# A change to a kernel

A Trainium2 kernel in Tile for eight cores. Each change is traced through the code before it is run; then its result is given, and at the end why.

## The inputs

From the reference program:

~~~python
kernel_name = 'mk_seq_preln_d2_jaxref_r4_a160ed'
~~~

The reference program's inputs, by name, type and shape, before any split over the cores:

~~~text
L0_attn_x: bfloat16 [2, 2048, 256]
L0_attn_Wqkv: bfloat16 [768, 256]
L0_attn_Wproj: bfloat16 [256, 256]
L0_attn_bproj: bfloat16 [256]
L0_ffn_gate_w: bfloat16 [8, 256]
L0_ffn_w1: bfloat16 [8, 256, 256]
L0_ffn_w3: bfloat16 [8, 256, 256]
L0_ffn_w2: bfloat16 [8, 256, 256]
L1_attn_Wq: bfloat16 [256, 256]
L1_attn_Wk: bfloat16 [256, 256]
L1_attn_Wv: bfloat16 [256, 256]
L1_attn_Wo: bfloat16 [256, 256]
L1_ffn_centroid: bfloat16 [8, 256]
L1_ffn_Wg: bfloat16 [8, 256, 684]
L1_ffn_bg: bfloat16 [8, 684]
L1_ffn_W1: bfloat16 [8, 256, 684]
L1_ffn_b1: bfloat16 [8, 684]
L1_ffn_W2: bfloat16 [8, 684, 256]
L1_ffn_b2: bfloat16 [8, 256]
~~~

## The kernel

This version passes the check below. Parts that the changes do not touch are left out, as marked.

~~~python
import math
import ml_dtypes
import numpy as np
from concourse import mybir
BF = mybir.dt.bfloat16
F32 = mybir.dt.float32
U32 = mybir.dt.uint32
AF = mybir.ActivationFunctionType
OP = mybir.AluOpType
AX = mybir.AxisListType
ALL = [list(range(8))]
CORES = ("core_a", "core_b", "hbm")
def input_shard_spec():
    return {
        "L0_attn_x": (None, CORES, None),
        "L0_ffn_w1": (CORES, None, None),
        "L0_ffn_w3": (CORES, None, None),
        "L0_ffn_w2": (CORES, None, None),
        "L1_attn_Wq": (CORES, None),
        "L1_attn_Wk": (CORES, None),
        "L1_attn_Wv": (CORES, None),
        "L1_attn_Wo": (CORES, None),
    }
def _consts():
    r = np.arange(128)
    ident = np.eye(128)
    same = (r[:, None] // 16) == (r[None, :] // 16)
# ... lines 28 to 31 left out
    hi = np.where(lead, 0.0, 5.0)[:, None]
    xb = np.full((128, 1), 1.0 + 1e-6)
    par = (r // 16) % 2
    iota = np.tile(np.arange(8.0)[None, :], (128, 1))
    cf = np.concatenate(
        [mask8, -hi, hi, xb, (par == 0)[:, None], (par == 1)[:, None], iota,
         np.full((128, 4), -0.5), np.full((128, 4), 0.5), np.full((128, 4), math.e),
         np.eye(128)[:, :16], np.ones((128, 128)), ((r[:, None] // 16) % 4 == np.arange(4)[None, :]), lead[:, None] * -1.0, lead[:, None] * 1.0], 1)
    return cb.astype(ml_dtypes.bfloat16), cf.astype(np.float32)
def kernel(tc, ins, outs):
    nc = tc.nc
    V, S, G, T, Y = nc.vector, nc.scalar, nc.gpsimd, nc.tensor, nc.sync
# ... lines 44 to 48 left out
    with ExitStack() as es:
# ... lines 50 to 55 left out
        ET = mybir.EngineType
        es.enter_context(tc.manual_schedule(engines={ET.PE, ET.Activation, ET.DVE, ET.Pool}))
        rot = [0]
        def pm(shape, dt, name):
            rot[0] = (rot[0] + 1) % 3
            return px(shape, dt, name) if rot[0] == 2 else pg(shape, dt, name)
        def pg(shape, dt, name):
            return pp.tile(shape, dt, name=name, tag="gu", bufs=2)
        def px(shape, dt, name):
            return pp.tile(shape, dt, name=name, tag="x", bufs=1)
        def psc(shape, dt, name):
            return pp.tile(shape, dt, name=name, tag="sc", bufs=2)
        xin = l0.tile([128, 4, 256], BF, name="xin")
        Y.dma_start(out=xin[:], in_=ins["L0_attn_x"].rearrange("b (i p) d -> p (b i) d", p=128))
        cb = cp.tile([128, 264], BF, name="cb")
        S.dma_start(out=cb[:], in_=cb_d[:, :])
        rows = l0.tile([1, 256], BF, name="rows")
        S.dma_start(out=rows[:], in_=ins["L0_attn_bproj"][:].rearrange("(o d) -> o d", o=1))
        wl = l0.tile([128, 3, 2, 256], BF, name="wl")
        wqkv = l0.tile([128, 6, 256], BF, name="wqkv", tag="wqkv")
        cf = cp.tile([128, cf_np.shape[1]], F32, name="cf")
# ... lines 77 to 81 left out
        wa = l0.tile([128, 256], BF, name="wa")
        for m, nm in enumerate(("Wq", "Wk", "Wv", "Wo")):
            Y.dma_start(out=wa[32 * m:32 * m + 32, :], in_=ins["L1_attn_" + nm][:, :])
        wpr = l0.tile([128, 2, 256], BF, name="wpr")
        Y.dma_start(out=wpr[:], in_=ins["L0_attn_Wproj"].rearrange("(c p) d -> p c d", p=128))
        gc = cp.tile([16, 256], BF, name="gc")
        Y.dma_start(out=gc[0:8, :], in_=ins["L0_ffn_gate_w"][:, :])
        Y.dma_start(out=gc[8:16, :], in_=ins["L1_ffn_centroid"][:, :])
        brow = cp.tile([128, 128], BF, name="brow")
# ... lines 91 to 94 left out
        b2r = cp.tile([8, 256], BF, name="b2r")
# ... lines 96 to 106 left out
        onesb = cp.tile([1, 128], BF, name="onesb")
        V.memset(onesb[:], 1.0)
        vext = l0.tile([128, 4, 2, 129], BF, name="vext")
        V.memset(vext[:, :, :, 128:129], 1.0)
        vmes, kmes, kall, vall = [], [], [], []
        for b in range(2):
            vmes.append(cp.tile([128, 2, 16, 17], BF, name=f"vme{b}"))
            kmes.append([cp.tile([128, 256], BF, name=f"kme0{g}") for g in range(2)] if b == 0 else [cp.tile([128, 512], BF, name="kme1")])
            kall.append([cp.tile([128, 8, 256], BF, name=f"ka0{g}") for g in range(2)] if b == 0 else [cp.tile([128, 8, 512], BF, name="ka1")])
            vall.append(cp.tile([128, 8, 544], BF, name=f"va{b}"))
            V.memset(vmes[b][:, :, :, 16:17], 1.0)
        def keys(b, g):
            return kall[0][g][:] if b == 0 else kall[1][0][:].rearrange("p r (g t) -> p r g t", g=2)[:, :, g]
        wg = cp.tile([128, 2, 43 * 128], BF, name="wg")
        wu = cp.tile([128, 2, 43 * 128], BF, name="wu")
        def load_gu():
            for c in range(2):
                for w, nm in ((wg, "L1_ffn_Wg"), (wu, "L1_ffn_W1")):
                    for h in range(2):
                        Y.dma_start(out=w[:, c, h * 2736:(h + 1) * 2736].rearrange("p (e h) -> p e h", e=4),
                                    in_=ins[nm][4 * h:4 * h + 4, c * 128:(c + 1) * 128, :].rearrange("e p h -> p e h"))
# ... lines 128 to 130 left out
        x1 = cp.tile([128, 4, 256], F32, name="x1")
        x2 = cp.tile([128, 4, 256], F32, name="x2")
        neglead, lead1 = cf[:, 181:182], cf[:, 182:183]
        EPS = 1e-6
        def ln(src, n, tag):
            st = sp.tile([128, n, 6], F32, name="st", tag="st" + tag)
            mv = sp.tile([128, n, 2], F32, name="mv", tag="mv" + tag)
            for t in range(n):
                V.bn_stats(st[:, t], src(t))
            for t in range(n):
                V.bn_aggr(mv[:, t], st[:, t])
            rs = sp.tile([128, n], F32, name="rs", tag="rs" + tag)
            ve = sp.tile([128, n], F32, name="ve", tag="ve" + tag)
            V.tensor_scalar(ve[:], mv[:, :, 1], 1e-5, None, op0=OP.add)
            G.tensor_tensor(rs[:], ve[:], eneg[:, :n], op=OP.pow)
            return mv, rs
        def pw(src, n, tag):
            o = sp.tile([128, n], F32, name="pw", tag="pw" + tag)
            G.tensor_tensor(o[:], src, epos[:, :n], op=OP.pow)
            return o
        def top2(lg, tag):
            m8 = sp.tile([128, 8], F32, name="m8", tag="m8" + tag)
            i8 = sp.tile([128, 8], U32, name="i8", tag="i8" + tag)
            f8 = sp.tile([128, 2], F32, name="f8", tag="f8" + tag)
            V.max(m8[:], lg)
            V.max_index(i8[:], m8[:], lg)
            V.tensor_copy(f8[:], i8[:, 0:2])
            return m8, f8
        def weights(dst, f8, th, half):
            w01 = sp.tile([128, 2], F32, name="w01", tag="w01")
            V.tensor_scalar(w01[:, 0:1], th[:], 0.5 * half, 0.5 * half, op0=OP.mult, op1=OP.add)
            V.tensor_scalar(w01[:, 1:2], th[:], -0.5 * half, 0.5 * half, op0=OP.mult, op1=OP.add)
            t1 = sp.tile([128, 8], F32, name="t1", tag="t1")
            t2 = sp.tile([128, 8], F32, name="t2", tag="t2")
            V.tensor_scalar(t1[:], iota8, f8[:, 0:1], w01[:, 0:1], op0=OP.is_equal, op1=OP.mult)
            V.tensor_scalar(t2[:], iota8, f8[:, 1:2], w01[:, 1:2], op0=OP.is_equal, op1=OP.mult)
            V.tensor_add(dst, t1[:], t2[:])
        def bcast(dst, src):
            with tc.collective(replica_groups=ALL, shared_outs=[dst[:]], sems=1) as cc:
                (r0,) = cc.sems
                n = cc.remote_dma_broadcast_einops(dst[:], src, remote_sem=r0, repeat="R p f -> S p R f")
                cc.wait_inc(r0, n, acquire=[dst[:]])
        wqkvT = l0.tile([128, 2, 768], BF, name="wqkvT")
        xnTs = [l0.tile([128, 2, 256], BF, name=f"xnT{b}") for b in range(2)]
        wmA = l0.tile([128, 1024], BF, name="wmA")
        wmB = l0.tile([128, 768], BF, name="wmB")
        wallA = cp.tile([128, 8, 1024], BF, name="wallA", tag="wallA")
        wallB = cp.tile([128, 8, 768], BF, name="wallB", tag="wallB")
# ... lines 179 to 186 left out
        xn = l0.tile([128, 4, 256], BF, name="xn")
# ... lines 188 to 206 left out
        phk = l0.tile([128, 4, 256], BF, name="phk")
        kvss = [l0.tile([128, 2, 17], F32, name=f"kvs{b}") for b in range(2)]
        kvas = [l0.tile([128, 8, 34], F32, name=f"kva{b}") for b in range(2)]
# ... lines 210 to 218 left out
        def q_mm(b):
            qp = (psc if b else pm)([128, 2, 256], F32, "qp")
            qps.append(qp)
            for g in range(2):
                for c in range(2):
                    T.matmul(qp[:, g], wqkvT[:, c, g * 128:(g + 1) * 128], xnTs[b][:, c], start=(c == 0), stop=(c == 1))
        def key_exp(b):
            ek = l0.tile([128, 2, 256], BF, name="ek", bufs=2)
            S.activation(ek[:], kvps[b][:, :, 0:256], AF.Exp)
            S.copy(vext[:, 2 * b:2 * b + 2, :, 0:128], kvps[b][:, :, 256:512].rearrange("p i (g m) -> p i g m", g=2))
            return ek
        def key_min(ek):
            V.tensor_scalar(ek[:], ek[:], 1.0, None, op0=OP.min)
        def key_phi(b, ek):
            V.scalar_tensor_tensor(phk[:, 2 * b:2 * b + 2], kvps[b][:, :, 0:256], 0.0, ek[:], op0=OP.max, op1=OP.add)
        def sums_mm(b):
            kp = pm([128, 2, 129], F32, "kp")
            for g in range(2):
                for i in range(2):
                    T.matmul(kp[:, g], phk[:, 2 * b + i, g * 128:(g + 1) * 128], vext[:, 2 * b + i, g], start=(i == 0), stop=(i == 1))
            return kp
        def sums(b, kp):
            km = l0.tile([128, 2, 8, 16], BF, name="km", bufs=2)
            V.tensor_mul(km[:], kp[:, :, 0:128].rearrange("p g (h m) -> p g h m", h=8), mask8.unsqueeze(1).unsqueeze(3).to_broadcast([128, 2, 8, 16]))
            V.tensor_reduce(kvss[b][:, :, 0:16], km[:].rearrange("p g h m -> p g m h"), axis=AX.X, op=OP.add)
            V.tensor_copy(kvss[b][:, :, 16:17], kp[:, :, 128:129])
            bcast(kvas[b], kvss[b][:].rearrange("p a b -> p (a b)"))
        def q_exp(b):
            eq = l0.tile([128, 2, 256], BF, name="eq", tag=f"eq{b}")
            S.activation(eq[:], qps[b][:], AF.Exp)
            return eq
        def q_phi(b, eq):
            qT = l0.tile([128, 2, 256], BF, name=f"qT{b}")
            qTs.append(qT)
            V.tensor_scalar(eq[:], eq[:], 1.0, None, op0=OP.min)
            V.scalar_tensor_tensor(qT[:], qps[b][:], 0.0, eq[:], op0=OP.max, op1=OP.add)
        def kv_recv(b):
            kvr = l0.tile([128, 2, 17], F32, name="kvr", bufs=2)
            V.tensor_reduce(kvr[:].rearrange("p a b -> p (a b)"), kvas[b][:].rearrange("p r f -> p f r"), axis=AX.X, op=OP.add)
            kvbd = l0.tile([128, 2, 8, 17], BF, name="kvbd", bufs=2)
            V.tensor_mul(kvbd[:], kvr[:].unsqueeze(2).to_broadcast([128, 2, 8, 17]),
                         mask8.unsqueeze(1).unsqueeze(3).to_broadcast([128, 2, 8, 17]))
            kvbds.append(kvbd)
# ... lines 262 to 276 left out
        bbs = l0.tile([128, 256], BF, name="bbs")
# ... lines 278 to 290 left out
        wprT = l0.tile([128, 2, 256], BF, name="wprT")
# ... lines 292 to 296 left out
        gcT = cp.tile([128, 2, 16], BF, name="gcT")
# ... lines 298 to 301 left out
        def out0(b):
# ... lines 303 to 309 left out
            den = sp.tile([128, 2, 16], F32, name="den")
            V.tensor_scalar(den[:], o17[:, :, :, 16], 1e-6, None, op0=OP.add)
            V.reciprocal(den[:], den[:])
            oa = l0.tile([128, 2, 16, 16], BF, name="oa", bufs=2)
# ... lines 314 to 320 left out
            oT = l0.tile([128, 2, 2, 128], BF, name="oT", bufs=2)
# ... lines 322 to 329 left out
        we0 = cp.tile([128, 4, 8], F32, name="we0")
        x2Ts = {"late": False}
        def moe0_head(b):
# ... lines 333 to 335 left out
            for i in range(2):
                xm = wp.tile([128, 256], BF, name="xm", bufs=2)
# ... lines 338 to 340 left out
            x2T = wp.tile([128, 2, 256], BF, name="x2T", bufs=2)
# ... lines 342 to 348 left out
        def moe0_route(b):
# ... lines 350 to 356 left out
            m8 = sp.tile([128, 2, 8], F32, name="rm8")
            i8 = sp.tile([128, 2, 8], U32, name="ri8")
            f8 = sp.tile([128, 2, 2], F32, name="rf8")
            dif = sp.tile([128, 2], F32, name="rdif")
# ... lines 361 to 367 left out
            th = sp.tile([128, 2], F32, name="rth")
            S.activation(th[:], dif[:], AF.Tanh, scale=0.5)
            yield
            w = sp.tile([128, 2, 2], F32, name="rw")
            V.tensor_scalar(w[:, 0], th[:], 0.5 * half, 0.5 * half, op0=OP.mult, op1=OP.add)
            V.tensor_scalar(w[:, 1], th[:], -0.5 * half, 0.5 * half, op0=OP.mult, op1=OP.add)
            tk = sp.tile([128, 2, 2, 8], F32, name="rtk")
# ... lines 375 to 379 left out
        def moe0_gu(b, e, defer=False):
# ... lines 381 to 386 left out
            sg = l0.tile([128, 2, 256], BF, name="sg", bufs=2)
            S.activation(sg[:], gu[:, 0], AF.Silu)
            def product():
                hh = wp.tile([128, 2, 256], BF, name="hh", bufs=3)
                V.tensor_mul(hh[:], sg[:], gu[:, 1])
                return hh
            return product if defer else product()
        def moe0_dn(b, e, hh, alloc):
            dp = alloc([128, 2, 256], F32, "dp")
# ... lines 396 to 398 left out
            if alloc is not px and (b == 1 or e < 6):
                ys = l0.tile([128, 2, 256], BF, name="ys", bufs=2)
# ... lines 401 to 407 left out
        EARLY = 3
        lk = {"x": None, "g": None}
        def moe0_late(b):
            x2T = x2Ts[b]
            def dn(e, hh):
                lk["x"] = "A"
                dp = px([128, 2, 256], F32, "dp")
                for i in range(2):
                    for f in range(2):
                        T.matmul(dp[:, i], hh[:, f, i * 128:(i + 1) * 128], wallB[:, e, f * 256:(f + 1) * 256], start=(f == 0), stop=(f == 1))
                    yield 262
                lk["x"] = None
                for i in range(2):
                    t = 2 * b + i
                    V.scalar_tensor_tensor(x1[:, t], dp[:, i], we0[:, t, e:e + 1], x1[:, t], op0=OP.mult, op1=OP.add)
            prev = None
            for e in range(EARLY, 8):
                gu = []
                lk["g"] = "A"
                for k in range(2):
                    gp = pg([128, 2, 256], F32, "g0")
                    for f in range(2):
                        for c in range(2):
                            T.matmul(gp[:, f], wallA[:, e, k * 512 + c * 256 + f * 128:k * 512 + c * 256 + f * 128 + 128], x2T[:, c], start=(c == 0), stop=(c == 1))
                        if f == 0:
                            if k == 1:
                                th = wp.tile([128, 2, 256], BF, name="th0", bufs=2)
# ... lines 435 to 437 left out
                    if k == 1:
                        ga = wp.tile([128, 2, 256], BF, name="ga0", bufs=2)
                        V.scalar_tensor_tensor(ga[:], th[:], 1.0, gu[0][:], op0=OP.add, op1=OP.mult)
                        hh = wp.tile([128, 2, 256], BF, name="hh", bufs=3)
# ... lines 442 to 452 left out
        waT = cp.tile([128, 2, 4, 256], BF, name="waT")
        qpad = cp.tile([128, 2, 2, 4, 256], BF, name="qpad")
        qss = []
        qwait = [False]
        def prep(b):
            st = sp.tile([128, 2, 6], F32, name="pst")
            mv = sp.tile([128, 2, 2], F32, name="pmv")
# ... lines 460 to 463 left out
            rs = sp.tile([128, 2], F32, name="prs")
# ... lines 465 to 468 left out
            spt = wp.tile([128, 2, 256], F32, name="spt", bufs=1)
            ss = sp.tile([128, 2], F32, name="ss")
            sqj = wp.tile([128, 256], BF, name="sqj", bufs=1)
            for i in range(2):
                V.tensor_scalar(spt[:, i], x1[:, 2 * b + i], mv[:, i, 0:1], rs[:, i:i + 1], op0=OP.subtract, op1=OP.mult)
                V.tensor_scalar(spt[:, i], spt[:, i], -8.0, 8.0, op0=OP.max, op1=OP.min)
                if b == 0:
                    S.activation(sqj[:, 1:256], spt[:, i, 1:256], AF.Square, accum_out=ss[:, i:i + 1])
                else:
                    V.scalar_tensor_tensor(sqj[:, 1:256], spt[:, i, 1:256], 1.0, spt[:, i, 1:256], op0=OP.mult, op1=OP.mult, accum_out=ss[:, i:i + 1])
            yield
            rt3 = sp.tile([128, 3, 2], F32, name="rt3")
# ... lines 481 to 488 left out
            z = sp.tile([128, 2], F32, name="z")
            w_ = sp.tile([128, 2], F32, name="w_")
            V.tensor_scalar(z[:], rt3[:, 0], 1.0 + EPS, None, op0=OP.max)
            V.tensor_add(w_[:], z[:], rt3[:, 1])
            lnw = sp.tile([128, 2], F32, name="lnw")
            d0 = sp.tile([128, 2], F32, name="d0")
            dn = sp.tile([128, 2], F32, name="dn")
# ... lines 496 to 502 left out
            fv = sp.tile([128, 2], F32, name="fv")
            V.scalar_tensor_tensor(fv[:], lnw[:], 0.001, dn[:], op0=OP.max, op1=OP.mult)
            vb = wp.tile([128, 2, 256], BF, name="vb")
# ... lines 506 to 509 left out
            vT = wp.tile([128, 2, 256], BF, name="vT")
# ... lines 511 to 516 left out
            def projmm(which):
                pr = pm([128, 2, 256], F32, "pr")
                for g in range(2):
                    for c in range(2):
                        T.matmul(pr[:, g], waT[:, c, which, g * 128:(g + 1) * 128], vT[:, c], start=(c == 0), stop=(c == 1))
                return pr
            def proj(which, pr=None):
                cl = wp.tile([128, 2, 256], BF, name="cl", bufs=2)
                pr = pr or projmm(which)
                V.tensor_scalar(cl[:], pr[:], lo5, hi5, op0=OP.max, op1=OP.min)
                sq = wp.tile([128, 2, 256], BF, name="sq", bufs=2)
                V.tensor_mul(sq[:], cl[:], cl[:])
                return cl, sq
            def vproj():
                vp = pm([128, 2, 256], F32, "vp")
                for i in range(2):
                    for c in range(2):
                        T.matmul(vp[:, i], vT[:, c, i * 128:(i + 1) * 128], waT[:, c, 2], start=(c == 0), stop=(c == 1))
                return vp
            def vfin(vp, cpy):
                cpy(vmes[b][:, :, :, 0:16], vp[:].rearrange("p i (h m) -> p i h m", h=16))
                bcast(vall[b], vmes[b][:].rearrange("p a b c -> p (a b c)"))
            qs = wp.tile([128, 2, 256], BF, name="qs", bufs=2)
            qss.append(qs)
            if b == 0:
                def mm(dst, which, g):
                    for c in range(2):
                        T.matmul(dst, waT[:, c, which, g * 128:(g + 1) * 128], vT[:, c], start=(c == 0), stop=(c == 1))
                def clip(pr, shape, tags):
                    cl = wp.tile(shape, BF, name="clh", tag=tags[0], bufs=2)
                    V.tensor_scalar(cl[:], pr[:], lo5, hi5, op0=OP.max, op1=OP.min)
                    sq = wp.tile(shape, BF, name="sqh", tag=tags[1], bufs=2)
                    return cl, sq
                def lead(sq, shape, alloc, tag):
                    sm = alloc(shape, F32, "sm")
                    T.matmul(sm[:], bsum, sq[:], start=True, stop=True)
                    x0 = wp.tile(shape, BF, name="x0h", tag=tag, bufs=2)
                    S.activation(x0[:], sm[:], AF.Sqrt, bias=xb1)
                    return x0
                def kfin(g, x0, cl):
                    V.scalar_tensor_tensor(kmes[0][g][:], x0, neglead, cl, op0=OP.mult, op1=OP.add)
                    bcast(kall[0][g], kmes[0][g][:])
                def qfin(g, x0, cl):
                    V.scalar_tensor_tensor(qs[:, g], x0, lead1, cl, op0=OP.mult, op1=OP.add)
                    for p_ in range(4):
                        V.tensor_scalar(qpad[:, 0, g, p_], qs[:, g], par[p_], None, op0=OP.mult)
# ... lines 563 to 584 left out
            xe = wp.tile([128, 2, 2, 8, 16], BF, name="xe", bufs=1)
            V.memset(xe[:], 0.0)
            def roots(sq, sign):
# ... lines 588 to 593 left out
                sr = sp.tile([128, 32], F32, name="sr")
# ... lines 595 to 633 left out
        def drain(it):
            for _ in it:
                pass
        def chain(*its):
            for it in its:
                yield from it
        bcol = cp.tile([128, 2, 43], BF, name="bcol")
        bcolf = cp.tile([128, 2, 43], F32, name="bcolf")
        csqb = cp.tile([128, 8], F32, name="csqb")
        def late_consts():
# ... lines 644 to 652 left out
            csq = sp.tile([16, 1], F32, name="csq")
            cj = wp.tile([16, 256], BF, name="cj")
            V.scalar_tensor_tensor(cj[:], gc[:], 1.0, gc[:], op0=OP.mult, op1=OP.mult, accum_out=csq[:])
            cdg = sp.tile([16, 16], F32, name="cdg")
# ... lines 657 to 665 left out
        def idle(n):
            for _ in range(n):
                yield
        def wat_copies():
            wat = wallB[:, :, 512:768].rearrange("p r (c m e) -> p c m r e", c=2, m=4)
            for c in range(2):
                for m in range(4):
                    G.tensor_copy(waT[:, c, m].rearrange("p (r e) -> p r e", r=8), wat[:, c, m])
                yield
        o0, o1, h0 = out0(0), out0(1), moe0_head(0)
        h1 = moe0_head(1)
        kv_recv(0)
        next(o0)
        next(o0)
        q_phi(1, eq1)
        kv_recv(1)
        for it in (o0, o0, o1, h0, o1, h0, h0):
            next(it)
        drain(wat_copies())
        r0 = moe0_route(0)
# ... lines 686 to 688 left out
        for e in range(1, 8):
# ... lines 690 to 692 left out
            if e < 7:
                next(side, None)
        moe0_dn(0, 7, hp, pm)
        p0 = prep(0)
        f_, h_ = [], []
        for k, _ in enumerate(p0):
            if k == 0:
                next(side, None)
                next(side, None)
            if k == 4:
                drain(side)
# ... lines 704 to 707 left out
            if k in (8, 9):
                for e in ((0, 1) if k == 8 else (2,)):
                    moe0_dn(1, e, h_[e], psc if e == 2 else pm)
        e0.close()
        wqs = ExitStack()
        wq = wqs.enter_context(tc.sbuf_pool(name="work1", bufs=2, reuse_waits="tile"))
        wds = {}
        def load_wd():
            for h, es_ in enumerate(((0, 1, 3, 4), (2, 5, 6, 7))):
                n = sum(span[e][1] - span[e][0] + 1 for e in es_)
                wd = cp.tile([128, n, 256], BF, name=f"wd{h}", tag=("wallB", "wallA")[h])
# ... lines 719 to 742 left out
        def gate_gu():
            V.memset(wg[:, :, 5472:5504], 0.0)
            V.memset(wu[:, :, 5472:5504], 0.0)
            for w in (wg, wu):
                for c in range(2):
                    for h in range(2):
                        V.tensor_copy(w[0:1, c, h * 2736:h * 2736 + 1], vall[0][0:1, 0, 0:1])
            load_gu()
        cond = []
        def flag():
            mx = sp.tile([128, 5], F32, name="mx")
# ... lines 754 to 759 left out
            m2 = sp.tile([128, 2], F32, name="m2")
            V.tensor_reduce(m2[:, 0:1], mx[:, 0:3], axis=AX.X, op=OP.min)
            V.tensor_reduce(m2[:, 1:2], mx[:, 3:5], axis=AX.X, op=OP.max)
            fl = cp.tile([128, 8, 2], F32, name="fl")
# ... lines 764 to 766 left out
            fm = sp.tile([128, 2], BF, name="fm")
# ... lines 768 to 774 left out
            f2_ = sp.tile([1, 2], F32, name="f2_")
# ... lines 776 to 779 left out
            bad = cp.tile([1, 1], mybir.dt.int32, name="bad")
# ... lines 781 to 787 left out
        def emit_scores(s):
            blk, g, r, c = steps[s]
            b, i = blk // 2, blk % 2
            kk = keys(b, g)
            sc = psc([128, 2, 4, 128], F32, "scr")
            for j in range(2):
                T.matmul(sc[:, j], kk[64 * j:64 * j + 64, r, c * 128:(c + 1) * 128],
                         qpad[64 * j:64 * j + 64, b, g, :, i * 128:(i + 1) * 128], start=True, stop=True)
            scs[s] = sc
        def emit_exp(s):
            pt = wq.tile([128, 2, 4, 128], BF, name="pt", bufs=3 + 2)
            S.activation(pt[:].rearrange("p a b c -> p (a b c)"), scs.pop(s)[:].rearrange("p a b c -> p (a b c)"), AF.Exp, scale=0.25)
            pts[s] = pt
        def emit_av(s):
# ... lines 802 to 804 left out
            if first:
                avs[blk] = pp.tile([128, 16, 17], F32, name="av", tag="av", bufs=1)
# ... lines 807 to 814 left out
            if last:
                rec = sp.tile([128, 16], F32, name="rec")
                V.reciprocal(rec[:], av[:, :, 16])
                o_sb = wq.tile([128, 16, 16], BF, name="o_sb")
# ... lines 819 to 821 left out
        def pro(t, gap=1, last=False):
# ... lines 823 to 828 left out
            oT = wq.tile([128, 2, 128], BF, name="oT2", bufs=1)
# ... lines 830 to 835 left out
            o2s = wq.tile([128, 256], F32, name="o2s", bufs=1)
            V.tensor_copy(o2s[:], o2[:])
            junk = wq.tile([128, 256], F32, name="junk", bufs=1)
            n2 = sp.tile([128, 1], F32, name="n2")
# ... lines 840 to 842 left out
            ex = sp.tile([128, 1], F32, name="ex")
# ... lines 844 to 846 left out
            ri = sp.tile([128, 2], F32, name="ri")
# ... lines 848 to 851 left out
            sh = sp.tile([128, 1], F32, name="sh")
# ... lines 853 to 855 left out
            s2 = sp.tile([128, 1], F32, name="s2")
# ... lines 857 to 866 left out
            xm = wq.tile([128, 256], BF, name="xm2", bufs=1)
# ... lines 868 to 874 left out
            x3T = wq.tile([128, 2, 128], BF, name="x3T")
            V.tensor_copy(x3T[:], tp[:])
            x3h = x3T
            if not last:
                x3h = wq.tile([128, 2, 128], BF, name="x3h")
                V.tensor_scalar(x3h[:], tp[:], 0.5, None, op0=OP.mult)
            we = sp.tile([128, 8], F32, name="we1")
            info[t] = (x3h, x3T, we, 1.0 if last else 2.0)
            yield
            lp = px([128, 8], F32, "lp2")
# ... lines 885 to 887 left out
            xf = wq.tile([128, 256], F32, name="xf2", bufs=1)
            V.tensor_scalar(xf[:], x2[:, t], mv[:, 0, 0:1], rs[:, 0:1], op0=OP.subtract, op1=OP.mult)
            xsq = sp.tile([128, 1], F32, name="xsq")
            V.scalar_tensor_tensor(junk[:], xf[:], 1.0, xf[:], op0=OP.mult, op1=OP.mult, accum_out=xsq[:])
            d2 = sp.tile([128, 8], F32, name="d2")
# ... lines 893 to 898 left out
            dif = sp.tile([128, 1], F32, name="dif2")
            V.tensor_sub(dif[:], ds[:, 0:1], ds[:, 1:2])
            yield
            th = sp.tile([128, 1], F32, name="th")
# ... lines 903 to 905 left out
            web = sp.tile([128, 8], BF, name="web")
# ... lines 907 to 911 left out
            weT = sp.tile([8, 128], BF, name="weT")
# ... lines 913 to 919 left out
        def chunks(q):
            return range(4 * q, min(4 * q + 4, 43))
        def gmm(dst, w, q, xT, ks=(0, 1, 2, 3)):
            for k, j in enumerate(chunks(q)):
                if k not in ks:
                    continue
                for c in range(2):
                    T.matmul(dst[:, k], w[:, c, 128 * j:128 * j + 128], xT[:, c], start=(c == 0), stop=(c == 1))
        def pav(shape, dt, name):
            return pp.tile(shape, dt, name=name, tag="av", bufs=1)
        def down_mm(e, st, alloc):
            return [dp for _, dp in down_part(e, st, alloc)][-1]
        def down_part(e, st, alloc):
            dp = alloc([128, 256], F32, "dp1")
            wd, base = wds[e]
            j0, j1 = span[e]
            for j in range(j0, j1 + 1):
                T.matmul(dp[:], st[j // 4][:, j % 4], wd[:, base + j - j0], start=(j == j0), stop=(j == j1))
                if j == j0 + 2:
                    yield 393, dp
            yield 131 * (j1 - j0 - 2), dp
        def down_add(t, e, dp):
            we = info[t][2]
            if e == 7:
                yms[t] = wq.tile([128, 256], BF, name="ym")
            V.scalar_tensor_tensor(yms[t][:] if e == 7 else x2[:, t], dp[:], we[:, e:e + 1], x2[:, t], op0=OP.mult, op1=OP.add)
        yms = {}
        def store(t):
            ym = yms[t]
            ya = wq.tile([128, 8, 256], BF, name="ya", bufs=1)
            bcast(ya, ym[:])
            ob = out[t // 2].rearrange("(r i p) d -> i p r d", r=8, i=2)
            Y.dma_start(out=ob[t % 2], in_=ya[:])
        f2 = "p a b -> p (a b)"
        use_act = [False]
        def moe1(t):
            x3h, x3T, we, _ = info[t]
            raw, st = {}, {}
            def gate(q, mul):
                gb, th, ub = raw.pop(q)
                n = len(chunks(q))
                ga = wq.tile([128, 4, 128], BF, name="ga1")
                V.scalar_tensor_tensor(ga[:, :n].rearrange(f2), th[:, :n].rearrange(f2), 1.0, gb[:, :n].rearrange(f2), op0=OP.add, op1=OP.mult)
                hh = wq.tile([128, 4, 128], BF, name="hh1", bufs=6)
                mul(hh[:, :n], ga[:, :n], ub[:, :n])
                st[q] = hh
            for h in range(2 * last_q + 7):
                q = h // 2
                if q <= last_q:
                    n, j = len(chunks(q)), 4 * q
                if h % 2 == 0 and q - 1 in raw:
                    th = wq.tile([128, 4, 128], BF, name="th1")
                    m = len(chunks(q - 1))
                    S.activation(th[:, :m], raw[q - 1][0][:, :m], AF.Tanh)
                    raw[q - 1][1] = th
                if h % 2 == 0:
                    if use_act[0] and q <= last_q:
                        yield from moe1_tail(t, q, st, lambda: [gate(k, V.tensor_mul) for k in list(raw)], True)
                        return
                    if q <= last_q:
                        while lk["g"] is not None:
                            yield
                        lk["g"] = "M"
                        gp = pg([128, 4, 128], F32, "gp1")
                        gmm(gp, wg, q, x3h, (0, 1))
                        yield 264
                        gmm(gp, wg, q, x3h, (2, 3))
                        gb = wq.tile([128, 4, 128], BF, name="gb1")
                        lk["g"] = None
                        V.tensor_add(gb[:, :n], gp[:, :n], bcol[:, 0, j:j + n].unsqueeze(2).to_broadcast([128, n, 128]))
                        yield 132 * (n - 2)
                elif q <= last_q:
                    while lk["g"] is not None:
                        yield
                    lk["g"] = "M"
                    up = pg([128, 4, 128], F32, "up1")
                    gmm(up, wu, q, x3T, (0, 1))
                    yield 264
                    gmm(up, wu, q, x3T, (2, 3))
                    ub = wq.tile([128, 4, 128], BF, name="ub1")
                    lk["g"] = None
                    V.tensor_add(ub[:, :n], up[:, :n], bcol[:, 1, j:j + n].unsqueeze(2).to_broadcast([128, n, 128]))
                    raw[q] = [gb, None, ub]
                    yield 132 * (n - 2)
                if h % 2 and 1 <= q <= last_q + 1:
                    gate(q - 1, G.tensor_mul)
                for e in range(8):
                    if 2 * need[e] + 6 == h:
                        while lk["x"] is not None:
                            yield
                        lk["x"] = "M"
                        for c, dp in down_part(e, st, px):
                            yield c
                        down_add(t, e, dp)
                        lk["x"] = None
                yield
            store(t)
            yield
        rot3 = [0]
        swap = [False]
        entered = [False]
        full = [0]
        held, adds, keeps = [], [], [1]
        def flush(keep=0):
            while adds:
                down_add(*adds.pop(0))
            while len(held) > keep:
                st, p_, u_, sgs, tag = held.pop(0)
                if not isinstance(sgs, list):
                    n = len(chunks(p_))
                    hh = wq.tile([128, 4, 128], BF, name="hh4", tag=tag[0], bufs=tag[1])
                    V.tensor_mul(hh[:, :n], sgs[:, :n], u_[:, :n])
                    st[p_] = hh
                    continue
                hh = wq.tile([128, 4, 128], BF, name="hh2", tag=tag[0], bufs=tag[1])
                for k, j in enumerate(chunks(p_)):
                    V.scalar_tensor_tensor(hh[:, k], u_[:, k], bcolf[:, 1, j:j + 1], sgs[k][:], op0=OP.add, op1=OP.mult)
                st[p_] = hh
        def moe1_tail(t, q0=0, st=None, before=None, rest_of=False):
            x3h, x3T, we, gs = info[t]
            entered[0] = True
            st = {} if st is None else st
            todo = [e for e in range(8) if 2 * need[e] + 6 >= 2 * q0]
            for q in range(q0, last_q + (4 if rest_of else 3)):
                nxt = None
                if q == q0 + 1 and before:
                    before()
                if q <= last_q:
                    rot3[0] += 1
                    if rot3[0] % 3 == 0:
                        g_, u_ = pg([128, 4, 128], F32, "gt1")[:], pg([128, 4, 128], F32, "ut1")[:]
                    else:
                        gu = psc([128, 2, 4, 128], F32, "gu1")
                        g_, u_ = gu[:, 0], gu[:, 1]
                    gmm(g_, wg, q, x3h)
                    gmm(u_, wu, q, x3T)
                    flush(keeps[0])
                    if (rest_of and (not full[0] & 2 or full[0] & 4 and q % 2 == 0)) or (not rest_of and (q == last_q or q % 2 and q < last_q - 1)):
                        sg = wq.tile([128, 4, 128], BF, name="sg4", tag="th1")
                        ub = wq.tile([128, 4, 128], BF, name="ub4", tag="ub1")
                        for k, j in enumerate(chunks(q)):
                            S.activation(sg[:, k], g_[:, k], AF.Silu, bias=bcolf[:, 0, j:j + 1], scale=gs)
                        for k, j in enumerate(chunks(q)):
                            S.activation(ub[:, k], u_[:, k], AF.Identity, bias=bcolf[:, 1, j:j + 1])
                        nxt = (st, q, ub, sg, ("hh1", 6) if rest_of else ("hh2", 6))
                    sgs = []
                    for k, j in enumerate(chunks(q) if nxt is None else ()):
                        sg = wq.tile([128, 128], BF, name="sg1", tag=("th1", "gb1", "ub1", "ga1")[k])
                        S.activation(sg[:], g_[:, k], AF.Silu, bias=bcolf[:, 0, j:j + 1], scale=gs)
                        sgs.append(sg)
                    nxt = nxt or (st, q, u_, sgs, ("hh1", 6) if rest_of else ("hh2", 6))
                flush(0 if nxt is None or not rest_of else keeps[0])
                if nxt:
                    held.append(nxt)
                while not full[0] & 1 and todo and need[todo[0]] + (3 if rest_of else 2) <= q:
                    while len(adds) > (1 if full[0] & 4 else 0):
                        down_add(*adds.pop(0))
                    e = todo.pop(0)
                    swap[0] = not swap[0]
                    adds.append((t, e, down_mm(e, st, px if swap[0] and full[0] & 4 else pav)))
                yield
            flush()
            store(t)
            yield
        N = len(steps)
        sideA = chain(moe0_late(1), prep(1), flag())
        sideB = chain(load_wd(), late_consts())
        pros, moes = [], []
        ended = set()
        def step_(key, it):
            try:
                return next(it)
            except StopIteration:
                ended.add(key)
        def free(me, banks="xg"):
            return all(lk[k] in (None, me) for k in banks)
        def advance(key, it, credit, must=""):
            while credit > 0 or any(lk[k] == key for k in must):
                c = step_(key, it)
                if c is None:
                    break
                credit -= c
            return credit
        def all_moes():
            for t in range(3):
                while t not in info:
                    yield
                yield
                yield from moe1(t)
        rest = all_moes()
        ca = cm = 0
        emit_scores(0)
        for s in range(N):
            if s + 1 < N:
                emit_scores(s + 1)
            emit_exp(s)
            if lk["x"] == "P":
                lk["x"] = None
            if s == 4:
                gate_gu()
            if s >= 2 and not (qwait[0] and s < 48):
                if free("A"):
                    ca = advance("A", sideA, min(ca, 0) + 650)
            if s >= 20 and x2Ts["late"] and free("B"):
                step_("B", sideB)
            if s >= 32 and s % 32 == 3 + 1:
                t = s // 32 - 1
                pros.append((t, pro(t)))
            for t, p in pros:
                if t not in ended and free("P", "x"):
                    step_(t, p)
            if s % (8 if s < 64 else 4):
                advance("M", rest, 1e9)
            if s >= 3:
                emit_av(s - 3)
        for s in range(N - 3, N):
            emit_av(s)
        use_act[0] = True
        lk["x"] = None
        full[0] = 3
        while not entered[0]:
            next(rest)
        p = pro(3, 0, True)
        next(p)
        npro = 1
        full[0] = 0
        while 3 not in info:
            next(p)
            npro += 1
            if npro <= 6:
                full[0] = 3 if npro >= 4 else 0
                keeps[0] = 0 if npro == 2 else 1
                next(rest, None)
        full[0] = 6
        keeps[0] = 1
        flush()
        next(p)
        pace = [3, 1, 1, 0, 1]
        for q, _ in enumerate(moe1_tail(3)):
            if q < 5:
                next(rest, None)
            for _ in range(pace[q] if q < 5 else 1):
                step_(3, p)
            next(rest, None)
        drain(p)
        drain(rest)
        drain(sideA)
        wqs.close()
        def exact(t):
            b, i = t // 2, t % 2
            mx = wq.tile([128, 16, 4], F32, name="mxs")
            mq = wq.tile([128, 16], BF, name="mq")
            for h in range(16):
                g, j, p_ = h // 8, h % 8 // 4, h % 4
                for u in range(4):
                    sm = psc([128, 2, 256], F32, "smx")
                    T.matmul(sm[:], qpad[64 * j:64 * j + 64, b, g, p_, i * 128:(i + 1) * 128], keys(b, g)[64 * j:64 * j + 64, 2 * u:2 * u + 2, :], start=True, stop=True)
                    V.tensor_reduce(mx[:, h, u:u + 1], sm[:].rearrange("p a b -> p (a b)"), axis=AX.X, op=OP.max)
            V.tensor_reduce(mq[:], mx[:], axis=AX.X, op=OP.max)
            tp = px([16, 128], BF, "tpmq")
            T.transpose(tp[:], mq[:], ident)
            nm = wq.tile([16, 16, 128], BF, name="nm")
            V.tensor_mul(nm[:], tp[:].unsqueeze(1).to_broadcast([16, 16, 128]), id16.unsqueeze(2).to_broadcast([16, 16, 128]))
            mb = wq.tile([128, 16, 128], BF, name="mb")
            for u in range(4):
                mp = pg([128, 4, 128], F32, "mp")
                T.matmul(mp[:], on16[:], nm[:, 4 * u:4 * u + 4], start=True, stop=True)
                V.tensor_copy(mb[:, 4 * u:4 * u + 4], mp[:])
            for s in range(32 * t, 32 * t + 32):
                emit_scores(s)
                sc, g = scs[s], steps[s][1]
                V.tensor_sub(sc[:].rearrange("p j q t -> p (j q) t"), sc[:].rearrange("p j q t -> p (j q) t"), mb[:, 8 * g:8 * g + 8])
                emit_exp(s)
                emit_av(s)
            drain(pro(t, 1, True))
            drain(moe1_tail(t))
        with tc.If(cond[0] != 0):
            with tc.sbuf_pool(name="work2", bufs=1) as wq:
                on16 = wq.tile([16, 128], BF, name="on16")
                V.memset(on16[:], 1.0)
                info.clear()
                for t in range(4):
                    exact(t)
~~~

## The check

Each version is built for the chip and then run in the instruction-level simulator with its race detector on. The run must end, and the outputs must be finite and agree with the reference within bounds. A version can fail by a data race, a semaphore race, a deadlock, NaN or inf, wrong values, a read of memory that it has not written, or a refusal by the build. The simulator fills memory that was never written with NaN and refuses most reads of bytes that still belong to an earlier tile. Tile gives a tile its slot at its first write; tiles of one tag take their slots in the order in which the code first writes them, while other ready work may be reordered; a deadlock over slots is found when the kernel is built.

## Change 1, to the kernel above

~~~diff
--- before.py
+++ after.py
@@ -1143,12 +1143,12 @@
         next(p)
         npro = 1
         full[0] = 0
+        next(rest)
         while 3 not in info:
             next(p)
             npro += 1
             if npro <= 6:
-                full[0] = 3 if npro >= 4 else 0
-                keeps[0] = 0 if npro == 2 else 1
+                full[0] = 0 if npro < 4 else 2 if npro == 6 else 3
                 next(rest, None)
         full[0] = 6
         keeps[0] = 1
~~~

### Trace

1. The hunk adds `next(rest)` after `full[0] = 0`, before the `while 3 not in info` loop. It drops `keeps[0] = 0 if npro == 2 else 1`. `full[0]` changes from 0,0,3,3,3 for npro 2..6 to 0,0,3,3,2. Touched through `moe1_tail(2, ...)`: PSUM tags `sc`, `gu`, `av`; SBUF tags `th1`, `gb1`, `ub1`, `ga1` (2 slots) and `hh1` (6 slots); the lists `held`, `adds`, `todo`.

2. Span facts: 684 columns per expert in chunks of 128 give last quads 1,2,4,5,6,8,9,10 and first quads 0,1,2,4,5,6,8,9, with `last_q` 10. The lines defining `need` and `span` are left out; these values follow from 43 chunks and the 2736-column halves. The pacing of `advance("M", rest, 1e9)` suggests an entry `q0` near 5 or 6, so several values are tried.

3. Trips for q0=6. Entry: q=6 with full 3, vector path, held=[6]. Added call: q=7, full 0, Act path, downs on. npro 2: q=8; npro 3: q=9, both Act path. npro 4: q=10, full 3, no downs. npro 5: q=11, no new product. npro 6: q=12, full 2, downs on. The final phase runs q=13 and `store`.

4. Does keeps=1 at q=7 starve a PSUM slot? Before, `flush(0)` emptied q=6 there; now `held` is [6, 7] after the trip. With `rot3` starting at 1: q6 sc, q7 sc, q8 gu pair, q9 sc, q10 sc. The gu pair at q8 needs no held slot. Its `flush(keeps[0])` then releases q6, so q9 finds a sc slot; q8's flush at q10 precedes any later gu pair. At most two trips are held across three places. Closed by `if rot3[0] % 3 == 0`.

5. Can the small SBUF tags lock? After entry, th1 holds th(5) and sg1(6), ub1 holds ub(5) and sg1(6), gb1 likewise. At q=7, `before()` runs `gate(5)` first; its `ga1` takes the slot of ga(4), and th, gb, ub of 5 are then released. `sg4` and `ub4` of q=7 use those. At q=8 the flush of 6 is written before the next `sg4`, freeing sg1(6). At q=9 the flush of 7 precedes its allocation, and at q=10 the flush of 8 precedes the four `sg1`. Two slots suffice each time.

6. Does a down read an `hh` not yet written? Condition `need[todo[0]] + 3 <= q` limits it to quad q-3, while keep=1 leaves everything to q-2 flushed. At q=7 it is quad 4, gated in `moe1`; at q=8 quad 5, gated by `before()`. No `st` key is missing.

7. Does `hh1` exceed 6? For q0=6, live quads: q7 {2..5}, e2 down; q8 {4,5,6}, e3 down; q9 {5,6,7}, e4 down; q10 {6,7,8}; q11 both flushes give {6..10}, five; q12 runs e5 and e6. For q0=5: q6 {1..4}, e1; q7 {2..5}, e2; q8 {4,5,6}, e3; q9 {5,6,7}; q10 {5..8}; q11 {5..10}, exactly six, then e4 and e5. For q0=4: q10 has {4..8}, then e3 and e4 run before the closing `flush()`, leaving {6..10}. All fit.

8. Could the generator reach `store(2)` with experts missing? It ends after q=13. For q0=7 the npro 6 trip is q=13 under full 2, so e5..e7 run and `yms[2]` exists. For q0=8 the last trip would be under full 3, but the pacing (about ten `h` steps left) does not reach that.

9. The `av` slot: with full 0 or 2, `px if swap[0] and full[0] & 4 else pav` always yields `pav`. Before each down, `while len(adds) > 0` drains the former one, so one slot serves. The last attention tile of that tag is read at `rec` and `o_sb` in `emit_av`, before these calls.

10. Does `pro(3)` wait on a gu slot held one step longer? `pro` is partly left out; its printed allocation is `px([128, 8], F32, "lp2")`, and the scheduler asks only `free("P", "x")`, so it claims tag x. The tail under full 0, 2, 3 uses no px.

11. Later phase: `flush()` empties `held`, `full[0] = 6`, `keeps[0] = 1` as before. The formula is the same on either path: scale `gs` with `bcolf` bias, then the product. Bank sharing and engine order get semaphores from the builder; the Trainium skill's PSUM page asks for bank-level guarding, and the two paths use whole-bank tiles.

12. No fault survives. The riskiest new situation is six live `hh1` tiles after the shifted downless trips; the restored downs at `2 if npro == 6` and the three full-0 trips keep it at six or fewer. The forecast is a pass, with a slot deadlock as the residual risk.

Verdict before the run: it passes the check (chance of passing: 82 in 100).

### Result

The version passed the check.

## Why change 1 passed

A near version deadlocked:

~~~text
concourse.bass_interp.DeadlockException: Deadlock detected!
Tile hh2_4167 (needed by I-4168, InstTensorScalarPtr from kernel.py::1036) is waiting for a slot of tag 'hh1' of pool 'work1' (bufs=6); all of that tag's slots are held by hh2_4002, hh2_4143, hh2_4162, hh4_4037, hh4_4077, hh4_4114.
Tile dp1_4241 (needed by I-4242, InstMatmult from kernel.py::937) is waiting for a slot of tag 'x' of pool 'ps' (bufs=1); all of that tag's slots are held by lp2_4172.
Tile sg1_4233 (needed by I-4234, InstActivation from kernel.py::1068) is waiting for a slot of tag 'th1' of pool 'work1' (bufs=2); all of that tag's slots are held by sg1_4148, sg1_4207.
[cut]
~~~

From that version to this one:

~~~diff
--- before.py
+++ after.py
@@ -1149,5 +1149,5 @@
             npro += 1
             if npro <= 6:
-                full[0] = 3 if npro >= 4 else 0
+                full[0] = 0 if npro < 4 else 2 if npro == 6 else 3
                 next(rest, None)
         full[0] = 6
~~~

The tightest place is tag `hh1`, `bufs=6`. With `full[0] & 1` set, a trip writes products but runs no down, so no `hh` is released. In the near version npro 4, 5 and 6 all ran with 3. The message shows the sum: one `hh2`, three `hh4` and two `hh2` hold all six slots, and `hh2_4167` is a seventh. Likely its writer is the `flush()` after the loop, whose scalar products come before any further down.

The names fix the entry: one vector trip, the three full-0 trips (the added `next(rest)`, npro 2, npro 3), then three vector products. So `q0` is at most 4; with spans derived from 684 columns the slot count fits 0, 1, 2 or 4 (not 3, where an `hh1` would also be held). The numbering speaks against 4: `lp2_4172` follows `hh2_4167` by five, as `hh2_4167` follows `hh2_4162`, while quad 10 has only three chunks.

The new line gives 2 at npro 6, so `while not full[0] & 1` opens. At `q0` 2 that trip is q=8 and e2 and e3 run, leaving quads 5 to 8 after `flush()`; at 4 it is q=10 and e3 and e4 run, leaving 6 to 10; at 0 it is q=6 with e0 and e1, leaving 2 to 6, and at 1 it is q=7 with e1 and e2, leaving 4 to 7. At most five live quads stand at that point. The deciding rule comes from the code (`bufs=6`, the downs' gate) and the message. The `x` wait is part of the cycle; the `th1` wait is likely a consequence.

On a chip. No chip run of this version is shown, and a pass in the simulator leaves that open.

The trace in hindsight. The forecast was right. Step 7 came closest, in its `q0=4` case, the one value it tried that fits the slot count: e3 and e4 before the closing `flush()`. Step 2 is false in "near 5 or 6": the near version's three vector products after three `hh4` need `q0` + 6 ≤ 10, so at most 4, and the entry precedes every changed line. Steps 3 to 6 traced 6, which did not occur; the values 0, 1 and 2, which fit the slot count, were not tried. Step 5 is also false in "the four `sg1`" at q=10: chunks 40 to 42 make three. Step 8's pacing and step 10's view of `pro` rested on left-out lines; the "about ten `h` steps" of step 8 falls with step 2, though its conclusion that an entry at 8 is not reached holds. Its doubt about a slot deadlock in step 12 is settled by the result.

To carry over. When a change moves trips that skip the consuming downs in a slot-limited schedule, count the live tiles up to the next release, including any `flush()` outside the loop, for every entry point the code allows.
